# A change to a kernel

A Trainium2 kernel in raw Bass. Each change is traced through the code before it is run; then its result is given, and at the end why.

## The inputs

The reference program's inputs, by name, type and shape:

~~~text
x: float32 [16, 128, 256]
ctx_1024: float32 [16, 128, 256]
mask_1x1xSxS2_if1: int32 [1, 1, 128, 128]
mask_BxSxS2_fk0: float32 [16, 128, 128]
g_xattn: float32 [2]
g_ffn: float32 [2]
L0_xattn_Wq: float32 [256, 256]
L0_xattn_bq: float32 [256]
L0_xattn_Wk: float32 [256, 256]
L0_xattn_bk: float32 [256]
L0_xattn_Wv: float32 [256, 256]
L0_xattn_bv: float32 [256]
L0_xattn_Wo: float32 [256, 256]
L0_xattn_bo: float32 [256]
L0_ffn_Wg: float32 [8, 256, 256]
L0_ffn_Wu: float32 [8, 256, 256]
L0_ffn_Wd: float32 [8, 256, 256]
L0_ffn_Wr: float32 [256, 8]
L0_ffn_temperature: float32 [1]
L1_xattn_Wq: float32 [256, 256]
L1_xattn_bq: float32 [256]
L1_xattn_Wk: float32 [256, 256]
L1_xattn_bk: float32 [256]
L1_xattn_Wv: float32 [256, 256]
L1_xattn_bv: float32 [256]
L1_ffn_wg: float32 [256, 8]
L1_ffn_w1: float32 [8, 256, 1024]
L1_ffn_w2: float32 [8, 1024, 256]
~~~

## The kernel

This version passes the check below. Parts that the changes do not touch are left out, as marked.

~~~python
import math
from contextlib import ExitStack
import numpy as np
import concourse.bass as bass
from concourse import mybir
ALU = mybir.AluOpType
ACT = mybir.ActivationFunctionType
AX = mybir.AxisListType
F32 = mybir.dt.float32
F32R = mybir.dt.float32r
BF16 = mybir.dt.bfloat16
I32 = mybir.dt.int32
P = 128
B, S, D = 16, 128, 256
K2 = D // P
H, DH = 16, 16
T = B * S
GB = 4
G = B // GB
GT = GB * S
UNITS = 2 * B
E = 8
I0 = 256
NF = G * E
GU, W2C = 4 * I0, 6 * I0
HT = 2 * S
NH = B // 2
STEPS = B + 5
# ... lines 29 to 41 left out
C_ID, C_TRI, C_ODD, C_IDX, C_REV, C_TOK, C_OWN = 0, 128, 256, 257, 257 + 128, 257 + 256, 257 + 260
# ... lines 43 to 73 left out
def block_kernel(nc, x, ctxT, maskf, mask0, gx, gf, wa0, bcols, bv0, bo0, w0, wrs, temp, wa1, bv1,
                 w1, w2, const, out, slots):
    with ExitStack() as ctx:
# ... lines 77 to 81 left out
        ps = psum
        MX, ST, TL, GA, UP, DN = 0, 2, 4, 5, 6, 7
        x_all = sb("x_all", B * ROW).rearrange("p (t c) -> p t c", c=ROW)
        cst = sb("cst", C_N)
        ident = cst[:, C_ID:C_ID + P]
# ... lines 87 to 121 left out
        xH = [[w[:, i * K2 * HT:(i + 1) * K2 * HT].rearrange("p (k t) -> p k t", k=K2) for w in xnT_both] for i in range(2)]
# ... lines 123 to 145 left out
        lgT = fcut(GT)
# ... lines 147 to 159 left out
        xn0 = [fcut(D) for _ in range(2)]
# ... lines 161 to 191 left out
        tok_idx = sb("tok_idx", B, I32)
# ... lines 193 to 221 left out
        c_hi, c_lo = sem("ctx_high"), sem("ctx_low")
        ln0, xt_tr, xt_hi, xt_lo = sem("xn_ready"), sem("xn_transposed"), sem("xnT_high"), sem("xnT_low")
        pj_k, pj_v, pj_q = sem("k_projected"), sem("v_projected"), sem("q_projected")
        k_hi, k_lo, k_m = sem("k_high"), sem("k_low"), sem("k_masked")
        v_ok = sem("v_ready")
        q_hi, q_lo, q_mh, q_m = sem("q_high"), sem("q_low"), sem("q_high_masked"), sem("q_low_masked")
# ... lines 228 to 231 left out
        ln1, x1t, x1_hi, x1_lo = sem("xn1_ready"), sem("xn1_transposed"), sem("xn1T_high"), sem("xn1T_low")
# ... lines 233 to 237 left out
        hh, hl, dn, ac = sem("h_high"), sem("h_low"), sem("down_ready"), sem("x_accumulated")
        lg, lgc, lgt = sem("logits_ready"), sem("logits_copied"), sem("logits_transposed")
# ... lines 240 to 285 left out
        def slot_cols(t):
            return t.rearrange("p k (b t) -> p b k t", b=2)
        def in_bank(i):
            return ps[:, i, :].rearrange("p (b k t) -> p b k t", b=2, k=K2)
# ... lines 290 to 295 left out
        def runs(n):
            return 0 <= n < NF
        @block.sync
        def _(sp):
# ... lines 300 to 329 left out
            x_load(2, 4, B)
# ... lines 331 to 333 left out
            for b in range(STEPS):
                for n in experts_of(b):
                    if runs(n) and n + 2 < NF:
# ... lines 337 to 340 left out
                if b % 2 and h + 2 < NH:
                    sp.wait_ge(c_lo, h + 1)
                    ctx0_load(h + 2)
            sp.wait_ge(pv, B)
# ... lines 345 to 365 left out
            sp.wait_ge(c_lo, NH)
# ... lines 367 to 369 left out
            with sp.Fori(0, G - 1) as g:
# ... lines 371 to 373 left out
            sp.wait_ge(c3_lo.sem, c3_lo.total(G))
            sp.wait_ge(s1m.sem, s1m.total(G))
            load4(0, slice(0, 1))
            base_out(G - 1)
            sp.wait_ge(s_disp, 16 * B + 16)
            sp.wait_ge(s_base, 16 * G)
            sp.wait_ge(dsb.sem, dsb.total(G))
            for n, tiles in enumerate((slice(0, 4), slice(4, B))):
                sp.dma_start(xs[:, tiles, :], slots[tiles.start * P:tiles.stop * P, :].rearrange("(t p) c -> p t c", p=P)
                             ).then_inc(s_xs[n], 16)
                if n == 0:
                    load4(1, slice(1, 2))
            with sp.Fori(0, E // 2 - 1) as g:
                for i in range(2):
                    sp.wait_ge(w4_hi.sem, w4_hi.now(g, 2 * i + 2))
                    alone(sp)
                    sp.wait_ge(w4_l1.sem, w4_l1.now(g, i + 1))
                    alone(sp)
                    sp.wait_ge(w4_l2.sem, w4_l2.now(g, i + 1))
                    alone(sp)
                    load4(i, bass.ds(2 * g + 2 + i, 1))
        @block.scalar
        def _(act):
            for s in (c3_hi,):
                s.credit(act)
            def ctx_high(h):
                act.wait_ge(s_c[h % 2], 16 * (h // 2) + 16)
                if h >= 2:
# ... lines 402 to 412 stand in the diff
                    if h >= 2:
                        act.wait_ge(k_m, 2 * (h - 2) + m + 1)
                        act.wait_ge(sc_k, 4 * (h - 1))
                    act.activation(kT[h % 2][0][:, m, :], halves(bank)[:, m, :], ACT.Identity, bias=biasc[:, 2 + m:3 + m]
                                   ).then_inc(k_hi, 1)
            def q_high(h, bank):
                act.wait_ge(pj_q, 2 * h + 2)
                for m in range(2):
                    if h >= 2:
                        act.wait_ge(sc_q, 4 * (h - 1))
                    act.activation(qT[h % 2][:, m, :], halves(bank)[:, m, :], ACT.Identity, bias=biasc[:, m:m + 1]
                                   ).then_inc(q_hi, 1)
                for m in range(2):
                    act.wait_ge(q_hi, 2 * h + m + 1)
                    if h >= 2:
                        act.wait_ge(sc_k, 4 * (h - 1))
                    for r in range(2):
                        act.activation(qM[h % 2][0][:, m, r, :], qT[h % 2][:, m, :], ACT.Copy, scale=parity[:, r:r + 1]
                                       ).then_inc(q_mh, 1)
# ... lines 432 to 437 left out
            def o_copy(b):
# ... lines 439 to 441 left out
                act.activation(oT_raw, ps[:, TL, :].rearrange("p (c q) -> p c q", c=4), ACT.Copy).then_inc(o_raw, 1)
            def o_high(b):
# ... lines 444 to 446 left out
                act.activation(oT[0], front(TL), ACT.Copy).then_inc(oT_hi, 1)
            def x1_high(b):
                act.wait_ge(x1t, b + 1)
                act.activation(xnF[b // GB % 2][0][:, :, b % GB * P:(b % GB + 1) * P], front(TL), ACT.Copy).then_inc(x1_hi, 1)
            def silu(n, m):
# ... lines 452 to 455 left out
                act.activation(gu[i % 2], ps[:, GA, :], ACT.Silu).then_inc(sl, 1)
            def h_high(n, m):
# ... lines 458 to 461 left out
                act.activation(hT[n % 2][0][:, m, :], gu[i % 2], ACT.Copy).then_inc(hh, 1)
            def routing_exps(g):
                act.wait_ge(r_z, g + 1)
                act.activation(rt[2], rt[1], ACT.Exp, scale=-1.0).then_inc(r_inh, 1)
                act.wait_ge(r_dist, g + 1)
                act.activation(rt[4], rt[3], ACT.Exp, scale=-1.0 / 0.1).then_inc(r_in, 1)
                act.activation(rt[5], rt[3], ACT.Exp, scale=-1.0 / 0.3).then_inc(r_out, 1)
            def ctx3_high(g):
                act.wait_ge(s_c3, g * 16 + 16)
                act.wait_ge(pv3.sem, pv3.before(g, 2))
                act.activation(cT[0], c_in, ACT.Copy).then_inc(c3_hi.sem, 1)
            ctx_high(0)
            def weights_high(n):
                m = ORDER0[n]
                act.wait_ge(s_waraw[m], 16)
                act.activation(wa[0][:, m, :, :], wa0_raw[:, m, :, :], ACT.Copy).then_inc(s_wa_hi, 1)
            for n in range(3):
# ... lines 479 to 537 stand in the diff
            def split(g, i, a):
                act.wait_ge(s_raw4[i], 32 * g + 32)
                if not isinstance(g, int) or (g, i) != (0, 0):
                    act.wait_ge(d4.sem, d4.before(g, i + 1))
                act.activation(w4[i][0][:, a, :], raw4[i][:, a, :], ACT.Copy).then_inc(w4_hi.sem, 1)
            def turn3(ga, gb, gn):
                if gb is not None:
                    act.wait_ge(t1.sem, t1.now(gb, 1))
                    act.wait_ge(a1.sem, a1.before(gb, 2))
                    act.activation(p1T, ps[:, 4, :].rearrange("p (b q) -> p b q", b=GB), ACT.Copy).then_inc(p1_ok.sem, 1)
                    if ga is None:
                        act.wait_ge(a1.sem, a1.total(G))
                        split(0, 0, 0)
                if ga is not None:
                    for c in range(2):
                        act.wait_ge(nat.sem, nat.now(ga, 2 * c + 2))
                        act.wait_ge(pq3.sem, pq3.before(ga, 2))
                        act.activation(two_seqs(xnT[0], c), in_bank(2 + c), ACT.Copy).then_inc(na_hi.sem, 1)
# ... lines 556 to 563 left out
                if gb is not None:
                    for c in range(2):
                        act.wait_ge(nbt.sem, nbt.now(gb, 2 * c + 2))
                        act.wait_ge(l1.sem, l1.before(gb, 1))
                        act.activation(two_seqs(xnT_b[0], c), in_bank(6 + c), ACT.Copy).then_inc(nb_hi.sem, 1)
                if gn is not None:
                    ctx3_high(gn)
                if gb is not None:
                    act.wait_ge(l1.sem, l1.now(gb, 1))
                    act.wait_ge(l1t.sem, l1t.before(gb, 1))
                    act.activation(lg1T[0:E, :], ps[0:E, 5, :], ACT.Copy).then_inc(l1c.sem, 1)
# ... lines 575 to 584 left out
            with act.Fori(0, G - 2) as g:
                turn3(g + 1, g, g + 2)
            turn3(G - 1, G - 2, None)
            turn3(None, G - 1, None)
            for s in (di_hi, h1_hi):
                s.credit(act)
            def slots_high(g, i):
                act.wait_ge(xd_t.sem, xd_t.now(g, i + 1))
                act.wait_ge(h1.sem, h1.before(g, 8 * i + 8))
                act.activation(slot_cols(diT[i][0]), in_bank(6 + i), ACT.Copy).then_inc(di_hi.sem, 1)
# ... lines 595 to 599 left out
            def turn(g, last):
                for i in range(2):
                    nxt = (g, 1) if i == 0 else (g + 1, 0)
                    more = i == 0 or not last
                    for f in range(8):
                        hidden(g, i, f)
                        if more and f == 1:
                            split(*nxt, 0)
                    if more:
                        slots_high(*nxt)
                        split(*nxt, 1)
# ... lines 611 to 616 left out
        def _(dve):
# ... lines 618 to 622 left out
            def weights_low(n):
                m = ORDER0[n]
                dve.wait_ge(s_wa_hi, n + 1)
                dve.tensor_tensor(wa[1][:, m, :, :], wa0_raw[:, m, :, :], wa[0][:, m, :, :], ALU.subtract).then_inc(s_wa_lo, 1)
            def constants_ready():
                dve.wait_ge(s_const, 16)
                su.done(dve.tensor_scalar(neg_ident[:, :], ident, -1.0, None, ALU.mult))
# ... lines 630 to 632 left out
                su.done(dve.tensor_scalar(ones_r[:, :], ident, 0.0, 1.0, ALU.mult, ALU.add))
                su.done(dve.tensor_copy(tri_b[:, :], cst[:, C_TRI:C_TRI + P]))
                su.done(dve.tensor_copy(ident_b[:, :], ident))
# ... lines 636 to 641 left out
            def small_ready():
# ... lines 643 to 655 left out
                su.done(dve.tensor_tensor(wr[1][:, :, :, 0:E], wr_raw, wr[0][:, :, :, 0:E], ALU.subtract))
                dve.tensor_scalar(bo0r, bo0r, tgate[:, 0:1], None, ALU.mult).then_inc(s_bo, 1)
                dve.wait_ge(su.sem, su.last)
            def x_of(g, b):
                if isinstance(g, int):
                    return x_all[:, g * GB + b, 0:D]
                return x_all[:, bass.ds(g * GB + b, 1), 0:D].rearrange("p a d -> p (a d)")
            def normalise(b, n, dst, done):
                dve.tensor_scalar(dst, x_all[:, b, 0:D], mv[:, n, 0:1], rstd[:, n:n + 1], ALU.subtract, ALU.mult
                                  ).then_inc(done, 1)
            def norm0(h):
                dve.wait_ge(s_x[min(h, 2)], 16)
                for i in range(2):
                    vs.done(dve.bn_stats(stats[:, i, :], x_all[:, 2 * h + i, 0:D]))
                dve.wait_ge(vs.sem, vs.last)
                for i in range(2):
                    vs.done(dve.bn_aggr(mv[:, i, :], stats[:, i, :]))
                dve.wait_ge(vs.sem, vs.last)
                reciprocal_root(dve, step, mv[:, 0:2, 1:2].rearrange("p n o -> p (n o)"), rstd[:, 0:2], newton[:, 0:2])
                if h:
# ... lines 676 to 684 stand in the diff
                    dve.scalar_tensor_tensor(kT[h % 2][1][:, m, :], halves(bank)[:, m, :], biasc[:, 2 + m:3 + m],
                                             kT[h % 2][0][:, m, :], ALU.add, ALU.subtract).then_inc(k_lo, 1)
            def v_add(h, bank):
                dve.wait_ge(pj_v, h + 1)
                dve.tensor_tensor(v0[h % 2][:, :, :, 0:DH], ps[:, bank, :].rearrange("p (b h d) -> p b h d", b=2, d=DH),
                                  bv0r.rearrange("p (o h d) -> p o h d", o=1, d=DH).to_broadcast([P, 2, H, DH]), ALU.add
                                  ).then_inc(v_ok, 1)
            def q_low(h, bank):
                dve.wait_ge(q_hi, 2 * h + 2)
                for m in range(2):
                    if h:
                        dve.wait_ge(q_m, 4 * (h - 1) + 2 * m + 2)
                    dve.scalar_tensor_tensor(qL[:, m, :], halves(bank)[:, m, :], biasc[:, m:m + 1], qT[h % 2][:, m, :],
                                             ALU.add, ALU.subtract).then_inc(q_lo, 1)
                for m in range(2):
                    dve.wait_ge(q_lo, 2 * h + m + 1)
                    for r in range(2):
                        dve.tensor_scalar(qM[h % 2][1][:, m, r, :], qL[:, m, :], parity[:, r:r + 1], None, ALU.mult
                                          ).then_inc(q_m, 1)
            def maximum(u):
# ... lines 705 to 707 left out
                dve.tensor_reduce(mx[u % 2], ps[:, MX:MX + 2, :].rearrange("p j (h k) -> p (j h) k", k=P), AX.X, ALU.max
                                  ).then_inc(mx_ok, 1)
            def o_normalise(b):
                o_ps = ps[:, TL, :].rearrange("p (h d) -> p h d", d=32)
# ... lines 712 to 718 left out
            def o_low(b):
                dve.wait_ge(oT_hi, b + 1)
                dve.tensor_tensor(oT[1], front(TL), oT[0], ALU.subtract).then_inc(oT_lo, 1)
            def residual(b):
# ... lines 723 to 725 left out
                dve.scalar_tensor_tensor(xo, ps[:, TL, 256:512], tgate[:, 0:1], xo, ALU.mult, ALU.add).then_inc(x1, 1)
# ... lines 727 to 739 left out
            def x1_low(b):
                dve.wait_ge(x1_hi, b + 1)
                sel = slice(b % GB * P, (b % GB + 1) * P)
                dve.tensor_tensor(xnF[b // GB % 2][1][:, :, sel], front(TL), xnF[b // GB % 2][0][:, :, sel], ALU.subtract
                                  ).then_inc(x1_lo, 1)
            def h_mult(n, m):
# ... lines 746 to 748 left out
                dve.tensor_tensor(gu[i % 2], gu[i % 2], ps[:, UP, :], ALU.mult).then_inc(hm, 1)
            def h_low(n, m):
                i = 2 * n + m
                dve.wait_ge(hh, i + 1)
                dve.tensor_tensor(hT[n % 2][1][:, m, :], gu[i % 2], hT[n % 2][0][:, m, :], ALU.subtract).then_inc(hl, 1)
# ... lines 754 to 785 left out
            def routing_z(g):
                dve.wait_ge(lgt, g + 1)
                if g:
                    dve.wait_ge(s_wexp, g)
                dve.tensor_scalar(rt[1], ps[:, MX + 1, 0:GB * E], scal[:, 5:6], -80.0, ALU.mult, ALU.max).then_inc(r_z, 1)
# ... lines 791 to 816 left out
            def x_norm3(g):
                dsa.last = 0
                if isinstance(g, int):
                    dve.wait_ge(ac, 2 * E)
                    dve.wait_ge(x1t, B)
# ... lines 822 to 831 left out
                for b in range(GB):
                    alone(dve)
                    steps.done(dve.bn_aggr(mv3[:, half * GB + b, :], st3[:, half * GB + b, :]))
                dve.wait_ge(steps.sem, steps.now(g, steps.last))
            def root3(steps, g, half):
                sel = slice(half * GB, (half + 1) * GB)
                reciprocal_root(dve, lambda ins: dve.wait_ge(steps.sem, steps.now(g, steps.done(ins))),
                                mv3[:, sel, 1:2].rearrange("p n o -> p (n o)"), rstd3[:, sel], newton3[:, sel])
            def normalise3(g, b, half, xn3, turned, sig):
                n = half * GB + b
                if b == 0:
                    dve.wait_ge(turned.sem, turned.before(g, GB))
                dve.tensor_scalar(xn3[b], x_of(g, b), mv3[:, n, 0:1], rstd3[:, n:n + 1], ALU.subtract, ALU.mult
                                  ).then_inc(sig.sem, 1)
            weights_low(0)
            norm0(0)
            constants_ready()
            weights_low(1)
# ... lines 850 to 856 stand in the diff
            dve.wait_ge(su.sem, su.last)
# ... lines 858 to 878 stand in the diff
                if 1 <= b <= B:
                    residual(b - 1)
                if runs(fa - 1):
                    accumulate(fa - 1, 1)
                if runs(fa):
# ... lines 884 to 891 stand in the diff
                    x_norm3(0)
                if runs(fb):
                    h_mult(fb, 0)
                if runs(fb - 1):
# ... lines 896 to 918 stand in the diff
                s.credit(dve)
            dve.wait_ge(ac, 2 * NF)
            def turn3(ga, gb, gn):
                dsb.last = 0
                def seqb(ins):
                    dve.wait_ge(dsb.sem, dsb.now(gb, dsb.done(ins)))
                if gb is not None:
                    dve.wait_ge(e1.sem, e1.now(gb, GB))
                    seqb(dve.reciprocal(gsc, sum1))
                    seqb(dve.tensor_scalar(gsc, gsc, tgate[:, 1:2], None, ALU.mult))
                if ga is not None:
                    for c in range(2):
                        dve.wait_ge(na_hi.sem, na_hi.now(ga, c + 1))
                        dve.tensor_tensor(two_seqs(xnT[1], c), in_bank(2 + c), two_seqs(xnT[0], c), ALU.subtract
                                          ).then_inc(na_lo.sem, 1)
                if gb is not None:
                    for b in range(GB):
# ... lines 936 to 950 left out
                if gb is not None:
# ... lines 952 to 955 left out
                    for c in range(2):
                        dve.wait_ge(nb_hi.sem, nb_hi.now(gb, c + 1))
                        dve.tensor_tensor(two_seqs(xnT_b[1], c), in_bank(6 + c), two_seqs(xnT_b[0], c), ALU.subtract
# ... lines 959 to 974 left out
                def pick_expert():
# ... lines 976 to 981 left out
                    dve.tensor_tensor(r3[2], lp, over8(top), ALU.subtract).then_inc(ex1.sem, 1)
# ... lines 983 to 1012 left out
            with dve.Fori(0, G - 2) as g:
                turn3(g + 1, g, g + 2)
            turn3(G - 1, G - 2, None)
            turn3(None, G - 1, None)
# ... lines 1017 to 1025 left out
            def slots_low(g, i):
                dve.wait_ge(di_hi.sem, di_hi.now(g, i + 1))
                dve.tensor_tensor(slot_cols(diT[i][1]), in_bank(6 + i), slot_cols(diT[i][0]), ALU.subtract
                                  ).then_inc(di_lo.sem, 1)
            def split_w2(g, i):
                dve.wait_ge(w4_hi.sem, w4_hi.now(g, 2 * i + 2))
                dve.tensor_tensor(w4[i][1][:, 1, :], raw4[i][:, 1, :], w4[i][0][:, 1, :], ALU.subtract).then_inc(w4_l2.sem, 1)
            def hidden_low(g, i, f):
                dve.wait_ge(h1_hi.sem, h1_hi.now(g, 8 * i + f + 1))
                dve.scalar_tensor_tensor(h4[i][1][:, f, :], ps[:, f % 4, 0:CAP], 0.0, h4[i][0][:, f, :], ALU.max, ALU.subtract
# ... lines 1036 to 1047 left out
            def turn(g, last):
                for i in range(2):
                    nxt = (g, 1) if i == 0 else (g + 1, 0)
                    more = i == 0 or not last
                    if more:
                        if i == 1:
                            dve.wait_ge(s_xs[1], 16)
                        slots_norm(*nxt)
                    for f in range(8):
                        hidden_low(g, i, f)
                    if more:
                        slots_low(*nxt)
                        split_w2(*nxt)
# ... lines 1061 to 1069 left out
        def _(pe):
            for s in (nat, pv3):
                s.credit(pe)
            THREE = ((0, 0), (0, 1), (1, 0))
            def product(dst, left, right, last_of=None):
                n = 0
                for k in range(K2):
                    for i, j in THREE:
                        mm = pe.matmul(dst, left(i, k), right(j, k), start=(n == 0), stop=(n == 3 * K2 - 1))
                        n += 1
                return mm
            def k_project(h, bank):
                pe.wait_ge(c_hi, h + 1)
                pe.wait_ge(c_lo, h + 1)
                for m in range(2):
                    product(ps[:, bank, m * HT:(m + 1) * HT], lambda i, k: wa[i][:, 1, k, m * P:(m + 1) * P],
                            lambda j, k: cH[h % 2][j][:, k, :]).then_inc(pj_k, 1)
            def v_project(h, bank):
                pe.wait_ge(c_lo, h + 1)
                for s in range(2):
# ... lines 1090 to 1100 stand in the diff
                for m in range(2):
                    product(ps[:, bank, m * HT:(m + 1) * HT], lambda i, k: wa[i][:, 0, k, m * P:(m + 1) * P],
                            lambda j, k: xH[h % 2][j][:, k, :]).then_inc(pj_q, 1)
            def hide_for_max(u):
                if u:
                    pe.wait_ge(mx_ok, u)
                if u % 8 == 3 and u > 8:
                    pe.wait_ge(r_z, u // 8)
                for j in range(2):
                    pe.matmul(ps[:, MX + j, :], ident_b[:, :], hide[:, 0:1, :].to_broadcast([P, 4, P]), start=True, stop=False,
                              skip_group_check=True)
            def hide_shifted(u):
                if u:
                    pe.wait_ge(ex, u)
                for j in range(2):
                    pe.matmul(ps[:, ST + j, :], ident_b[:, :], hide[:, 1:2, :].to_broadcast([P, 4, P]), start=True, stop=False,
                              skip_group_check=True)
            def scores_for_max(u):
# ... lines 1119 to 1123 left out
                for m in range(2):
                    for j in range(2):
                        r = 32 * (2 * gp + j)
                        mm = pe.matmul(ps[:, MX + j, m * 256:(m + 1) * 256], qT[h % 2][r:r + 32, m, t:t + P],
                                       kM[h % 2][r:r + 32, m, :, t:t + P], start=False, stop=True, skip_group_check=True)
                mm.then_inc(sc_q, 1)
            def scores_shifted(u):
                b, gp = u // 2, u % 2
                h, t = b // 2, b % 2 * P
                if u % 4 == 0:
                    pe.wait_ge(k_lo, 2 * h + 2)
# ... lines 1135 to 1138 left out
                        for j in range(2):
                            r = 32 * (2 * gp + j)
                            pe.matmul(ps[:, ST + j, m * 256:(m + 1) * 256], kT[h % 2][i][r:r + 32, m, t:t + P],
                                      qM[h % 2][jj][r:r + 32, m, :, t:t + P], start=False, stop=False, skip_group_check=True)
            def shift(u):
                pe.wait_ge(dg, u + 1)
                for j in range(2):
                    mm = pe.matmul(ps[:, ST + j, :], ones_r[:, :], diag[:, 4 * j:4 * j + 4, :],
                                   start=False, stop=True, skip_group_check=True)
                mm.then_inc(sc_k, 1)
            def scores(u):
                if u + 1 < UNITS:
                    hide_for_max(u + 1)
                hide_shifted(u)
                if u + 1 < UNITS:
                    scores_for_max(u + 1)
                scores_shifted(u)
                shift(u)
# ... lines 1157 to 1166 stand in the diff
                        c = 2 * gp + j
                        for s in range(4):
                            head = (s // 2) * 8 + c * 2 + s % 2
                            mm = pe.matmul(ps[32 * s:32 * s + 32, TL, c * P:(c + 1) * P], v0[h % 2][:, b % 2, head, :],
                                           probs[gp][:, 4 * j + s, :], start=True, stop=True, skip_group_check=True)
                mm.then_inc(pv, 1)
            def o_transpose(b):
                pe.wait_ge(o_raw, b + 1)
                for c in range(4):
                    mm = pe.transpose(ps[:, TL, c * P:(c + 1) * P], oT_raw[:, c, :], ident)
                mm.then_inc(o_tr, 1)
            def o_back(b):
                pe.wait_ge(o_n, b + 1)
                for k in range(K2):
                    mm = pe.transpose(ps[:, TL, k * P:(k + 1) * P], o_tok[:, k * P:(k + 1) * P], ident)
                mm.then_inc(o_nt, 1)
            def out_project(b):
                pe.wait_ge(oT_lo, b + 1)
                product(ps[:, TL, 256:512], lambda i, k: oT[i][:, k, :], lambda j, k: wa[j][:, 3, k, :]).then_inc(wo, 1)
            def x1_transpose(b):
                pe.wait_ge(ln1, b + 1)
                for k in range(K2):
                    mm = pe.transpose(ps[:, TL, k * P:(k + 1) * P], xn1[:, k * P:(k + 1) * P], ident)
                mm.then_inc(x1t, 1)
            def gate_up(n, m):
                g, i = n // E, 2 * n + m
                if m == 0:
                    pe.wait_ge(gu_lo, n + 1)
                    if n % E == 0:
                        pe.wait_ge(x1_lo, GB * g + GB)
                if i:
                    pe.wait_ge(sl, i)
                product(ps[:, GA, :], lambda a, k: w2s[n % 2][a][:, k * I0 + m * P:k * I0 + (m + 1) * P],
# ... lines 1200 to 1202 left out
                product(ps[:, UP, :], lambda a, k: w2s[n % 2][a][:, 2 * I0 + k * I0 + m * P:2 * I0 + k * I0 + (m + 1) * P],
                        lambda c, k: xnF[g % 2][c][:, k, :]).then_inc(up, 1)
            def down(n, half):
                if half == 0:
                    pe.wait_ge(d_lo, n + 1)
                    pe.wait_ge(hl, 2 * n + 2)
                if 2 * n + half:
                    pe.wait_ge(ac, 2 * n + half)
                for j in range(2):
                    t = 2 * half + j
                    mm = product(ps[:, DN, j * D:(j + 1) * D], lambda a, k: hT[n % 2][a][:, k, t * P:(t + 1) * P],
                                 lambda c, k: w2s[n % 2][c][:, GU + k * D:GU + (k + 1) * D])
                mm.then_inc(dn, 1)
            def logits0(g):
                pe.wait_ge(mx_ok, min(UNITS, 2 * GB * (g + 1) + 3))
                product(ps[:, MX, :], lambda i, k: wr[i][:, 0, k, :], lambda j, k: xnF[g % 2][j][:, k, :]).then_inc(lg, 1)
            def logits0_transpose(g):
                pe.wait_ge(lgc, g + 1)
                for t in range(GB):
                    mm = pe.transpose(ps[:, MX + 1, t * E:(t + 1) * E], lgT[0:E, t * P:(t + 1) * P], ident[0:E, 0:E])
                mm.then_inc(lgt, 1)
# ... lines 1224 to 1248 stand in the diff
                    o_back(b - 1)
                if runs(fa - 1):
                    down(fa - 1, 0)
                if runs(fa):
                    gate_up(fa, 1)
                if 1 <= b <= B:
                    out_project(b - 1)
                if runs(fa - 1):
                    down(fa - 1, 1)
                if b < B:
# ... lines 1259 to 1292 stand in the diff
                s.credit(pe)
            pe.wait_ge(sl, 2 * NF)
            pe.wait_ge(hm, 2 * NF)
            pe.wait_ge(x1_lo, B)
            pe.wait_ge(r_z, G)
            pe.wait_ge(s_wa1_lo, 1)
            def turn3(ga, gb):
                def transposes3(g, b, xn3, bank, sig, done):
                    pe.wait_ge(sig.sem, sig.now(g, b + 1))
                    for k in range(K2):
                        mm = pe.transpose(ps[:, bank + b // 2, (b % 2) * 256 + k * P:(b % 2) * 256 + (k + 1) * P],
                                          xn3[b][:, k * P:(k + 1) * P], ident)
                    mm.then_inc(done.sem, 1)
                if gb is not None:
                    for b in range(GB):
                        pe.wait_ge(e1.sem, e1.now(gb, b + 1))
                        mm = pe.transpose(ps[:, 4, b * P:(b + 1) * P], sc1[:, b, :], ident)
                    mm.then_inc(t1.sem, 1)
# ... lines 1311 to 1323 left out
                if gb is not None:
# ... lines 1325 to 1328 left out
                    for b in range(GB):
                        mm = pe.matmul(ps[:, 6 + b // 2, (b % 2) * D:(b % 2 + 1) * D], p1T[:, b, :], v1[:, b, :], start=True, stop=True)
                        if b % 2:
                            mm.then_inc(a1.sem, 1)
                if ga is not None:
# ... lines 1334 to 1337 left out
                    for c in range(2):
                        for i in range(2):
                            b = 2 * c + i
                            mm = product(ps[:, 2 + c, i * D:(i + 1) * D], lambda i, k: cT[i][:, k, b * P:(b + 1) * P],
                                         lambda j, k: wa[j][:, 2, k, :])
                        mm.then_inc(pv3.sem, 1)
# ... lines 1344 to 1350 left out
                if ga is not None:
# ... lines 1352 to 1356 left out
                    for b in range(GB):
                        for k in range(2):
                            mm = pe.matmul(ps[:, 4, b * P:(b + 1) * P], q1[:, k, b * P:(b + 1) * P], k1[:, k, b * P:(b + 1) * P],
                                           start=(k == 0), stop=(k == 1))
                    mm.then_inc(s1.sem, 1)
# ... lines 1362 to 1366 left out
                if gb is not None:
                    pe.wait_ge(l1c.sem, l1c.now(gb, 1))
                    alone(pe)
                    for b in range(GB):
                        mm = pe.transpose(ps[:, 5, b * E:(b + 1) * E], lg1T[0:E, b * P:(b + 1) * P], ident[0:E, 0:E])
                    mm.then_inc(l1t.sem, 1)
# ... lines 1373 to 1382 left out
            with pe.Fori(0, G - 1) as g:
                turn3(g + 1, g)
            turn3(None, G - 1)
            for s in (xd_t, h1, d4):
                s.credit(pe)
            def slots_transposed(g, i):
                pe.wait_ge(xd_ok.sem, xd_ok.now(g, 2 * i + 2))
                pe.wait_ge(di_lo.sem, di_lo.before(g, i + 1))
                for j in range(2):
                    for k in range(K2):
                        mm = pe.transpose(ps[:, 6 + i, j * 256 + k * P:j * 256 + (k + 1) * P], xd[j][:, k * P:(k + 1) * P], ident)
                mm.then_inc(xd_t.sem, 1)
# ... lines 1395 to 1404 left out
            def down4(g, i):
# ... lines 1406 to 1408 left out
                for j in range(2):
                    for f in range(8):
                        if j == 0:
                            pe.wait_ge(h1_lo.sem, h1_lo.now(g, 8 * i + f + 1))
                        for n, (a, b) in enumerate(THREE):
                            mm = pe.matmul(ps[:, 4 + i, j * D:(j + 1) * D], h4[i][a][:, f, j * P:(j + 1) * P],
                                           w4[i][b][:, 1, f * D:(f + 1) * D], start=(f == 0 and n == 0), stop=(f == 7 and n == 2))
                mm.then_inc(d4.sem, 1)
# ... lines 1417 to 1428 left out
        def _(pool):
            for s in (c3_lo, w4_l1, out_left):
                s.credit(pool)
            def ctx0_low(h):
                pool.wait_ge(c_hi, h + 1)
                pool.tensor_tensor(cH[h % 2][1], c_half[h % 2], cH[h % 2][0], ALU.subtract).then_inc(c_lo, 1)
# ... lines 1435 to 1449 left out
            def gate_up_split(n):
# ... lines 1451 to 1456 left out
                pool.tensor_tensor(w2s[i][1][:, 0:GU], raw[i][:, 0:GU], w2s[i][0][:, 0:GU], ALU.subtract).then_inc(gu_lo, 1)
            def down_split(n):
# ... lines 1459 to 1463 left out
                pool.tensor_tensor(w2s[i][1][:, GU:W2C], raw[i][:, GU:W2C], w2s[i][0][:, GU:W2C], ALU.subtract
# ... lines 1465 to 1479 left out
            for b in range(STEPS):
                fa, fb = experts_of(b)
                nxt = (b + 1) // 2 + 1
                if b < B:
                    diagonals(2 * b + 1)
                if runs(fa):
                    down_split(fa)
                if b % 2 and nxt < NH:
                    ctx0_low(nxt)
                if runs(fb) and fb:
                    gate_up_split(fb)
                if b < B:
                    x_with_bias(b)
                if b + 1 < B:
                    diagonals(2 * b + 2)
                if runs(fb) and fb:
                    down_split(fb)
                if b % 2 and nxt < NH:
                    k_masks(nxt)
# ... lines 1499 to 1501 left out
                elif runs(fb + 1):
                    gate_up_split(fb + 1)
            pool.wait_ge(s_wa1, 16)
            pool.wait_ge(wo, B)
            pool.tensor_copy(wa[0][:, 0:3, :, :], wa1_raw).then_inc(s_wa1_hi, 1)
            pool.wait_ge(s_wa1_hi, 1)
            pool.tensor_tensor(wa[1][:, 0:3, :, :], wa1_raw, wa[0][:, 0:3, :, :], ALU.subtract).then_inc(s_wa1_lo, 1)
            def split_w1(g, i):
                pool.wait_ge(w4_hi.sem, w4_hi.now(g, 2 * i + 1))
                pool.tensor_tensor(w4[i][1][:, 0, :], raw4[i][:, 0, :], w4[i][0][:, 0, :], ALU.subtract).then_inc(w4_l1.sem, 1)
            def ctx_low(g):
                pool.wait_ge(c3_hi.sem, c3_hi.now(g, 1))
                pool.tensor_tensor(cT[1], c_in, cT[0], ALU.subtract).then_inc(c3_lo.sem, 1)
# ... lines 1515 to 1521 left out
            for g in range(1, G):
# ... lines 1523 to 1525 left out
            dispatch(G - 2)
            split_w1(0, 0)
            dispatch(G - 1)
# ... lines 1529 to 1572 left out
def kernel(**inputs):
# ... lines 1574 to 1581 left out
    out = nc.dram_tensor("out", (B, S, D), F32, kind="ExternalOutput").ap()
# ... lines 1583 to 1586 left out
~~~

## The check

Each version is built for the chip and then run in the instruction-level simulator with its race detector on. The run must end, and the outputs must be finite and agree with the reference within bounds. A version can fail by a data race, a semaphore race, a deadlock, NaN or inf, wrong values, a read of memory that it has not written, or a refusal by the build. The simulator fills memory that was never written with NaN and refuses most reads of bytes that still belong to an earlier tile.

## Change 1, to the kernel above

~~~diff
--- before.py
+++ after.py
@@ -402,11 +402,11 @@
                     act.wait_ge(pj_k, 2 * (h - 2) + 2)
                     act.wait_ge(pj_v, h - 1)
                 act.activation(cH[h % 2][0], c_half[h % 2], ACT.Copy).then_inc(c_hi, 1)
-            def xn_high(h):
+            def xn_high(h, bank):
                 act.wait_ge(xt_tr, h + 1)
                 if h >= 2:
                     act.wait_ge(pj_q, 2 * (h - 2) + 2)
-                act.activation(slot_cols(xH[h % 2][0]), in_bank(TL), ACT.Copy).then_inc(xt_hi, 1)
+                act.activation(slot_cols(xH[h % 2][0]), in_bank(bank), ACT.Copy).then_inc(xt_hi, 1)
             def k_high(h, bank):
                 act.wait_ge(pj_k, 2 * h + 2)
                 for m in range(2):
@@ -479,59 +479,70 @@
                 weights_high(n)
             act.wait_ge(s_small, 16 * 8)
             k_high(0, GA)
-            xn_high(0)
+            xn_high(0, TL)
             weights_high(3)
             act.wait_ge(s_setup.sem, 6)
             q_high(0, DN)
             ctx_high(1)
             k_high(1, GA)
-            xn_high(1)
+            xn_high(1, TL)
             act.activation(tgate[:, :], scal[:, 0:4], ACT.Tanh).then_inc(s_tanh, 1)
             for b in range(STEPS):
                 fa, fb = experts_of(b)
+                nxt = (b + 1) // 2 + 1
+                ahead = nxt < NH
                 if 1 <= b <= B:
                     o_copy(b - 1)
-                if b % 2 and (b + 1) // 2 + 1 < NH:
-                    ctx_high((b + 1) // 2 + 1)
+                if b % 2 and ahead:
+                    ctx_high(nxt)
                 if b < B:
                     if b == 0:
                         act.wait_ge(s_wa_lo, 4)
                     exponential(2 * b)
+                if b < GB:
+                    if b % 2:
+                        k_high(nxt, GA)
+                    else:
+                        q_high(nxt, GA)
                 if runs(fa):
                     silu(fa, 0)
                 if 1 <= b <= B:
                     o_high(b - 1)
+                if b < GB and b % 2:
+                    xn_high(nxt, UP)
                 if runs(fa):
                     h_high(fa, 0)
                     silu(fa, 1)
                     h_high(fa, 1)
+                if 1 <= b <= B:
+                    x1_high(b - 1)
                 if b < B:
                     exponential(2 * b + 1)
-                if 1 <= b <= B:
-                    x1_high(b - 1)
                 if b == STEPS - 2:
                     ctx3_high(0)
                 if runs(fb):
                     silu(fb, 0)
-                if b % GB == 0 and b:
+                routed = b % GB == 0 and b and b // GB <= G
+                if routed:
                     g = b // GB - 1
-                    if g < G:
-                        act.wait_ge(lg, g + 1)
-                        if g:
-                            act.wait_ge(lgt, g)
-                        act.activation(lgT[0:E, :], ps[0:E, MX, :], ACT.Copy).then_inc(lgc, 1)
+                    act.wait_ge(lg, g + 1)
+                    if g:
+                        act.wait_ge(lgt, g)
+                    act.activation(lgT[0:E, :], ps[0:E, MX, :], ACT.Copy).then_inc(lgc, 1)
                 if runs(fb):
                     h_high(fb, 0)
-                if b % 2 and (b + 1) // 2 + 1 < NH:
-                    k_high((b + 1) // 2 + 1, TL)
-                if b % 2 == 0 and b // 2 + 1 < NH:
-                    q_high(b // 2 + 1, TL)
+                if b >= GB and ahead:
+                    if b % 2:
+                        k_high(nxt, TL)
+                    else:
+                        q_high(nxt, TL)
                 if runs(fb):
                     silu(fb, 1)
+                if b >= GB and ahead and b % 2:
+                    xn_high(nxt, TL)
+                if runs(fb):
                     h_high(fb, 1)
-                if b % 2 and (b + 1) // 2 + 1 < NH:
-                    xn_high((b + 1) // 2 + 1)
-                if b % GB == 0 and b and b // GB <= G:
+                if routed:
                     routing_exps(b // GB - 1)
             for s in (w4_hi, na_hi, nb_hi, k1_ok, q1_ok, e1, p1_ok, l1c, r1e):
                 s.credit(act)
@@ -676,9 +687,9 @@
                     dve.wait_ge(xt_tr, h)
                 for i in range(2):
                     normalise(2 * h + i, i, xn0[i], ln0)
-            def xn_low(h):
+            def xn_low(h, bank):
                 dve.wait_ge(xt_hi, h + 1)
-                dve.tensor_tensor(slot_cols(xH[h % 2][1]), in_bank(TL), slot_cols(xH[h % 2][0]), ALU.subtract).then_inc(xt_lo, 1)
+                dve.tensor_tensor(slot_cols(xH[h % 2][1]), in_bank(bank), slot_cols(xH[h % 2][0]), ALU.subtract).then_inc(xt_lo, 1)
             def k_low(h, bank):
                 dve.wait_ge(k_hi, 2 * h + 2)
                 for m in range(2):
@@ -850,7 +861,7 @@
             weights_low(2)
             dve.wait_ge(s_small, 16 * 8)
             k_low(0, GA)
-            xn_low(0)
+            xn_low(0, TL)
             values_ready()
             v_add(0, UP)
             weights_low(3)
@@ -858,21 +869,33 @@
             q_low(0, DN)
             norm0(1)
             k_low(1, GA)
-            xn_low(1)
+            xn_low(1, TL)
             maximum(0)
             small_ready()
             for b in range(STEPS):
                 fa, fb = experts_of(b)
+                nxt = (b + 1) // 2 + 1
+                ahead = nxt < NH
                 if b < B:
                     maximum(2 * b + 1)
+                if b < GB:
+                    if b % 2:
+                        k_low(nxt, GA)
+                    else:
+                        q_low(nxt, GA)
                 if 1 <= b <= B:
                     o_normalise(b - 1)
+                if b < GB:
+                    if b % 2:
+                        xn_low(nxt, UP)
+                    else:
+                        v_add(nxt, UP)
                 if runs(fa):
                     h_mult(fa, 0)
+                if 1 <= b <= B:
+                    o_low(b - 1)
                 if runs(fa - 1):
                     accumulate(fa - 1, 0)
-                if 1 <= b <= B:
-                    o_low(b - 1)
                 if runs(fa):
                     h_low(fa, 0)
                     h_mult(fa, 1)
@@ -884,8 +907,6 @@
                     h_low(fa, 1)
                 if b + 1 < B:
                     maximum(2 * b + 2)
-                if b % 2 and (b + 1) // 2 + 1 < NH:
-                    norm0((b + 1) // 2 + 1)
                 if 1 <= b <= B:
                     x1_low(b - 1)
                 if b == STEPS - 2:
@@ -896,23 +917,27 @@
                     accumulate(fb - 1, 0)
                 if runs(fb):
                     h_low(fb, 0)
-                if b % 2 and (b + 1) // 2 + 1 < NH:
-                    k_low((b + 1) // 2 + 1, TL)
-                if b % 2 == 0 and b // 2 + 1 < NH:
-                    q_low(b // 2 + 1, TL)
+                if b >= GB and ahead:
+                    if b % 2:
+                        k_low(nxt, TL)
+                    else:
+                        q_low(nxt, TL)
                 if runs(fb):
                     h_mult(fb, 1)
                 routed = b % GB == 0 and b and b // GB <= G
                 if routed:
                     routing_z(b // GB - 1)
+                if b >= GB and ahead:
+                    if b % 2:
+                        xn_low(nxt, TL)
+                    else:
+                        v_add(nxt, TL)
+                if runs(fb):
+                    h_low(fb, 1)
                 if runs(fb - 1):
                     accumulate(fb - 1, 1)
-                if runs(fb):
-                    h_low(fb, 1)
-                if b % 2 and (b + 1) // 2 + 1 < NH:
-                    xn_low((b + 1) // 2 + 1)
-                if b % 2 == 0 and b // 2 + 1 < NH:
-                    v_add(b // 2 + 1, TL)
+                if b % 2 == 0 and b // 2 + 2 < NH:
+                    norm0(b // 2 + 2)
                 if routed:
                     routing(b // GB - 1)
             for s in (nb, na_lo, nb_lo, v1_ok, s1m, m1, x3, ex1, oh1, dest, dsm, dsb):
@@ -1090,11 +1115,11 @@
                     mm = product(ps[:, bank, s * D:(s + 1) * D], lambda i, k: cH[h % 2][i][:, k, s * P:(s + 1) * P],
                                  lambda j, k: wa[j][:, 2, k, :])
                 mm.then_inc(pj_v, 1)
-            def xn_transpose(h):
+            def xn_transpose(h, bank):
                 pe.wait_ge(ln0, 2 * h + 2)
                 for s in range(2):
                     for k in range(K2):
-                        mm = pe.transpose(ps[:, TL, s * 256 + k * P:s * 256 + (k + 1) * P], xn0[s][:, k * P:(k + 1) * P], ident)
+                        mm = pe.transpose(ps[:, bank, s * 256 + k * P:s * 256 + (k + 1) * P], xn0[s][:, k * P:(k + 1) * P], ident)
                 mm.then_inc(xt_tr, 1)
             def q_project(h, bank):
                 pe.wait_ge(xt_lo, h + 1)
@@ -1157,10 +1182,12 @@
             def values(b):
                 h = b // 2
                 pe.wait_ge(ex, 2 * b + 2)
-                pe.wait_ge(v_ok, min(h + 2, NH) if b % 2 == 0 else h + 1)
+                pe.wait_ge(v_ok, min(h + 2, NH) if b % 2 == 0 and b >= GB else h + 1)
                 if b:
                     pe.wait_ge(x1_lo, b)
-                if b % 2 and h + 2 < NH:
+                else:
+                    pe.wait_ge(xt_lo, 2)
+                if b % 2 and b >= GB and h + 2 < NH:
                     pe.wait_ge(xt_lo, h + 3)
                 for gp in range(2):
                     for j in range(2):
@@ -1224,25 +1251,47 @@
             pe.wait_ge(s_wa_lo, 1)
             k_project(0, GA)
             pe.wait_ge(s_const, 16)
-            xn_transpose(0)
+            xn_transpose(0, TL)
             pe.wait_ge(s_wa_lo, 2)
             v_project(0, UP)
             pe.wait_ge(s_wa_lo, 3)
             q_project(0, DN)
             pe.wait_ge(k_lo, 2)
             k_project(1, GA)
-            xn_transpose(1)
+            xn_transpose(1, TL)
             pe.wait_ge(s_setup.sem, 8)
             hide_for_max(0)
             scores_for_max(0)
+            def first_piece(b, bank):
+                h = (b + 1) // 2 + 1
+                if b % 2:
+                    k_project(h, bank)
+                else:
+                    q_project(h, bank)
+            def second_piece(b, bank):
+                h = (b + 1) // 2 + 1
+                if b % 2:
+                    xn_transpose(h, bank)
+                else:
+                    v_project(h, bank)
             for b in range(STEPS):
                 fa, fb = experts_of(b)
+                nxt = (b + 1) // 2 + 1
                 if 1 <= b <= B:
                     values(b - 1)
                 if b < B:
                     scores(2 * b)
+                if b < GB:
+                    pe.wait_ge(k_lo, 2 * (b // 2) + 4)
+                    if b:
+                        pe.wait_ge(q_lo, 2 * ((b + 1) // 2) + 2)
+                    first_piece(b, GA)
                 if 1 <= b <= B:
                     o_transpose(b - 1)
+                if b < GB:
+                    pe.wait_ge(v_ok, (b + 1) // 2 + 1)
+                    pe.wait_ge(xt_lo, b // 2 + 2)
+                    second_piece(b, UP)
                 if runs(fa):
                     gate_up(fa, 0)
                 if 1 <= b <= B:
@@ -1259,34 +1308,30 @@
                     scores(2 * b + 1)
                 if 1 <= b <= B:
                     x1_transpose(b - 1)
+                if b == GB:
+                    pe.wait_ge(k_lo, 2 * nxt + 2)
+                    pe.wait_ge(xt_lo, nxt + 1)
                 if runs(fb):
                     gate_up(fb, 0)
                 routed = b % GB == 0 and b and b // GB <= G
                 if routed:
                     pe.wait_ge(x1_lo, b)
                     logits0(b // GB - 1)
-                nxt = (b + 1) // 2 + 1
-                if nxt < NH:
-                    if b:
-                        pe.wait_ge(x1_lo, b)
-                    if b % 2:
-                        k_project(nxt, TL)
-                    else:
-                        pe.wait_ge(xt_lo, nxt + 1)
-                        q_project(nxt, TL)
+                if b >= GB and nxt < NH:
+                    pe.wait_ge(x1_lo, b)
+                    first_piece(b, TL)
                 if runs(fb - 1):
                     down(fb - 1, 0)
                 if runs(fb):
                     gate_up(fb, 1)
                 if routed:
                     logits0_transpose(b // GB - 1)
-                if nxt < NH:
+                if b >= GB and nxt < NH:
                     if b % 2:
                         pe.wait_ge(k_lo, 2 * nxt + 2)
-                        xn_transpose(nxt)
                     else:
                         pe.wait_ge(q_lo, 2 * nxt + 2)
-                        v_project(nxt, TL)
+                    second_piece(b, TL)
                 if runs(fb - 1):
                     down(fb - 1, 1)
             for s in (nbt, pk3, pq3, s1, t1, a1, l1, l1t, loc1):
~~~

### Trace

**Step 1. The hunks in order, without judgement.**
- ACT `xn_high` gains a `bank`; it read TL (bank 4) before.
- ACT prologue passes TL. In the loop, for `b < GB` (GB = 4), `q_high`/`k_high` move up to just after `exponential(2 * b)` on bank GA (5), and `xn_high` moves to after `o_high` on UP (6). For `b >= GB` they stay late on TL. `x1_high` moves before `exponential(2 * b + 1)`.
- DVE `xn_low` gains a `bank`. `k_low`/`q_low` move to directly after `maximum(2 * b + 1)`, and `xn_low`/`v_add` move to after `o_normalise`, for `b < GB`. `o_low` moves before `accumulate(fa - 1, 0)`, and `norm0` moves to even steps.
- PE `xn_transpose` gains a `bank`; the waits of `values` change. `first_piece` on GA follows `scores(2 * b)`, and `second_piece` on UP follows `o_transpose`, for `b < GB`. At `b == GB` two waits are added before `gate_up(fb, 0)`.

**Step 2. Indices of the pieces.** `nxt = (b + 1) // 2 + 1`.
- b=0: q and v of pair 1.
- b=1: k and xn of pair 2.
- b=2: q and v of pair 2.
- b=3: k and xn of pair 3.
- b=4: q and v of pair 3 on TL.
- b=12: q and v of pair 7.
- b=13: nxt=8, which is not below NH=8, so nothing runs.

All three engines use the same formula, so no pair is skipped or repeated.

**Step 3. Trip b=0: are GA and UP free?** PE waits `pe.wait_ge(k_lo, 2 * (b // 2) + 4)`, that is 4. `k_low` increments by 2 per pair, so this means `k_low(0)` and `k_low(1)` are complete. Each waits `k_hi` for `2 * h + 2`, so ACT's reads of GA are complete too. `q_project(1, GA)` may overwrite.

For UP, `v_ok >= 1` means `v_add(0, UP)` has finished. `xt_lo >= 2` holds after `xn_low(1, TL)`, which DVE issues before the loop. `q_high(1, GA)` skips its `sc_q` and `sc_k` waits because h < 2. `q_low(1)` waits `q_m` for 2 and then 4, both supplied by `q_low(0)`. Trip 0 completes its projections.

`norm0(2)` now runs at the end of b=0 on DVE. It waits `xt_tr` for 2, supplied by `xn_transpose(1, TL)` in the prologue. This raises `ln0` to 6, in time for pair 2.

**Step 4. Trip b=1 on PE, in order.** `values(0)` needs `ex` 2, `v_ok` 1 and `xt_lo` 2. `exponential(0)` and `exponential(1)` are in ACT's step 0, so it proceeds.

`scores(2)` issues `scores_for_max(3)`, `scores_shifted(2)` and `shift(2)`. `shift` carries `mm.then_inc(sc_k, 1)`, so `sc_k` becomes 3 after units 0, 1 and 2.

`first_piece(1, GA)` is `k_project(2, GA)`. It waits `k_lo` 4 and `q_lo` 4, then `c_hi` 3 and `c_lo` 3.
- `ctx_high(2)` is early in ACT's step 1; its `pj_k` 2 and `pj_v` 1 come from the prologue.
- Pool's `ctx0_low(2)` follows `diagonals(3)`. By name that needs `maximum(3)`, whose scores were issued in `scores(2)`. The body of `diagonals` is left out.

So `k_project(2)` can finish, and `pj_k` reaches 6.

**Step 5. Trip b=1 on ACT.** `o_copy(0)`, `ctx_high(2)` and `exponential(2)` run, and then comes the moved `k_high(2, GA)`. Question: are its waits met at the new place? After `pj_k` 6 it executes, for h=2:

`act.wait_ge(k_m, 2 * (h - 2) + m + 1)` needs 1 or 2, which masks of pair 0 supply.

`act.wait_ge(sc_k, 4 * (h - 1))` needs 4. The wait protects `kT[0][0]`, which `scores_shifted` reads as `kT[h % 2][i]` for units 0 to 3, since `h = u // 4`.

After `scores(2)` only 3 increments exist. The fourth is `shift(3)`, inside `scores(3)`. ACT therefore stops until PE issues `scores(3)`.

**Step 6. Can PE reach `scores(3)` in trip b=1?** After `first_piece` PE runs `o_transpose(0)`, which waits `o_raw` 1, met by `o_copy(0)`. `second_piece(1, UP)` waits `v_ok` 2 and `xt_lo` 2, and `xn_transpose(2, UP)` waits `ln0` 6. All of these come from step 0.

Then PE meets `o_back(0)`, waiting `o_n` 1, and `out_project(0)`:

`pe.wait_ge(oT_lo, b + 1)`, that is `oT_lo >= 1`.

Only after `out_project(b - 1)` does the listing reach `scores(2 * b + 1)`, that is `scores(3)`. No expert work is needed for this argument.

**Step 7. Who increments `oT_lo`?** `o_low(0)` on DVE: `dve.tensor_tensor(oT[1], front(TL), oT[0], ALU.subtract).then_inc(oT_lo, 1)`, after `dve.wait_ge(oT_hi, b + 1)`. `oT_hi` comes from `o_high(0)` on ACT, and the new ACT order puts `o_high(b - 1)` after `k_high(nxt, GA)`. ACT is standing in `k_high(2)`.

DVE is blocked separately. Its step 1 is `maximum(3)`, then `k_low(2, GA)`, which waits `dve.wait_ge(k_hi, 2 * h + 2)`, that is 6. Those increments come from the stuck `k_high(2)`. `o_normalise(0)` and `o_low(0)` stand behind it.

The cycle on printed lines: ACT `k_high(2)` needs `sc_k` 4; that needs PE `shift(3)`, behind `out_project(0)`; that needs `oT_lo` 1 from DVE `o_low(0)`; that needs `oT_hi` from ACT `o_high(0)`, queued after `k_high(2)`. The Trainium skill's PSUM page says the ScalarE and VectorE queues are strict FIFO and matmuls run in program order, so no later instruction slips past.

**Step 8. Could another source raise `sc_k`?** The printed increment is one per `shift`. Four per pair matches `4 * (h - 1)` here and in `q_high`, so the count is one per unit. In the earlier order `k_high(2)` came late in step 1, after `exponential(3)`, with PE already past `scores(3)`; the same wait was then satisfiable. The move to before `o_high` leaves it unchanged.

**Step 9. Remaining places, briefly.** `q_high(2, GA)` at b=2 also needs `sc_k` 4 and `sc_q` 4, both issued in step 1 or earlier, so the even steps would be sound. At b=3, `k_high(3)` needs `sc_k` 8, while only units 0 to 6 are issued before `out_project(2)`: the same cycle again.

At b=4, PE waits `k_lo` 8 and `xt_lo` 4 before `gate_up` takes GA and UP, which covers pair 3's readers. The new reads of UP by `xn_high(2)` follow `xt_tr` 3. No unordered PSUM access appears before step 1's stop.

**Step 10. Weighing.** The cycle in trip b=1 does not depend on timing: every schedule reaches it, since each engine keeps its own order. No race, stale read or illegal operand was found earlier. The forecast is a deadlock, met first at `k_high(2, GA)`.

Verdict before the run: it deadlocks (chance of passing: 3 in 100).

### Result

The version deadlocked.

~~~text
DeadlockException: Deadlock detected!
simulate(): machine quiescent with 36 timeline(s) still parked — deadlock:
  core 0 I-1663: parked on SemWait { wait: SyncWait { sync_type: semaphore, id: 128, ant_name: Some("k_high"), wait_mode: sem_ge_imm, wait_value: Some(6), wait_reg: None }, receive_overhead_ns: 7 }
  core 0 I-355: parked on SemWait { wait: SyncWait { sync_type: semaphore, id: 139, ant_name: Some("scores_shifted"), wait_mode: sem_ge_imm, wait_value: Some(4), wait_reg: None }, receive_overhead_ns: 8 }
  core 0 I-4765: parked on SemWait { wait: SyncWait { sync_type: semaphore, id: 144, ant_name: Some("o_normalised"), wait_mode: sem_ge_imm, wait_value: Some(1), wait_reg: None }, receive_overhead_ns: 29 }
[cut]
~~~

## Trying a fix

Steps 5 to 7 found it: `k_high` 6 is `k_low(2)`, `scores_shifted` 4 is `k_high(2)`, `o_normalised` 1 is `o_back(0)`, before `out_project(0)`. The rest is cut. Issuing `scores(2 * b + 1)` before `o_transpose` on odd early trips supplies 4, and 8 at b=3, keeping early pieces.

~~~diff
--- before.py
+++ after.py
@@ -1287,4 +1287,6 @@
                         pe.wait_ge(q_lo, 2 * ((b + 1) // 2) + 2)
                     first_piece(b, GA)
+                    if b % 2:
+                        scores(2 * b + 1)
                 if 1 <= b <= B:
                     o_transpose(b - 1)
@@ -1305,5 +1307,5 @@
                 if runs(fa - 1):
                     down(fa - 1, 1)
-                if b < B:
+                if b < B and (b >= GB or b % 2 == 0):
                     scores(2 * b + 1)
                 if 1 <= b <= B:
~~~

`scores(3)` needs `exponential(2)`, `maximum(3)` and `diagonals(3)`, none of which stands behind `k_high(2)` or `k_low(2)`; `scores(7)` is alike. Each unit is still issued once and in order, so the counts hold. The risks are left-out waits in `diagonals` or `scores_for_max`, and a PSUM or buffer race in the moved pieces that the deadlock hid. The traced orders close, so passing is likelier than not. Chance of passing: 80 in 100.

The patched version passed the check.

The run confirms that issuing the odd early trips' `scores(2 * b + 1)` sooner lets every queue move, and that no second fault of the kind the check looks for was hidden; the patched version was not run on a chip. The patch cures the cycle and keeps the early pieces. It gives up `o_transpose` and `second_piece` ahead of those scores. The forecast's account of `diagonals(3)` guessed at left-out lines. Issuing the scores before `first_piece` would likely serve too.

## Why change 1 failed

The rule comes from the code: each in-order queue must be able to reach the increment that another queue awaits. Before the change, the same `sc_k` wait was protected by order: `k_high(2)` followed `exponential(3)` on ACT, and `k_low(2)` followed `o_normalise(0)` on DVE.

A chip would hang too: the debugging page lists unsatisfiable semaphore waits, and the PSUM page calls the ScalarE and VectorE queues strict FIFO (not run).

The trace in hindsight. Step 5 decided it: `sc_k` 4 wanted, 3 available. Step 6 has one false sentence: "All of these come from step 0". `xt_lo` 2 comes from `xn_low(1, TL)` before the loop, as step 3 itself says.

Steps 6 and 7 close the cycle through `oT_lo` and `o_high(0)`. That dependency exists, but the messages show a wait on `o_normalised` 1, so PE parks earlier, at `o_back(0)`. The reported cycle is shorter: `k_high(2)` needs `shift(3)`, which is behind `o_back(0)`; that needs `o_normalise(0)`, which is behind `k_low(2)`; and that needs `k_high(2)`. Step 7 does note `o_normalise(0)` behind `k_low(2)`.

Step 4 rested on the left-out body of `diagonals`; an ACT park on `sc_k` 4 means `pj_k` 6 had arrived, which settles that doubt. Step 9's second stop, `k_high(3)` wanting 8 with 7 issued, is gone from the patched version, where `scores(7)` is issued before `o_transpose(2)`.

To carry over. When a block with its waits is moved earlier in an engine's loop, count each awaited semaphore at the new place. Then check that the missing increment is not queued behind work that this engine, or one waiting on it, issues only afterwards.
